# A change to a kernel

A Trainium2 kernel in raw Bass. Each change is traced through the code before it is run; then its result is given, and at the end why.

## The inputs

From the reference program:

~~~python
kernel_name = 'mk_audio_tower_d2_tok_audfeat1024_r4_413e8f'
~~~

The reference program's inputs, by name, type and shape:

~~~text
x: float32 [8, 128, 256]
L0_tok_W: float32 [256, 128]
L0_tok_b: float32 [256]
L0_attn_Wq: float32 [256, 256]
L0_attn_Wk: float32 [256, 256]
L0_attn_Wv: float32 [256, 256]
L0_attn_Wo: float32 [256, 256]
L0_attn_bo: float32 [256]
L0_ffn_gate_w: float32 [8, 256]
L0_ffn_gate_b: float32 [8]
L0_ffn_w1: float32 [8, 256, 1024]
L0_ffn_b1: float32 [8, 1024]
L0_ffn_w2: float32 [8, 1024, 256]
L0_ffn_b2: float32 [8, 256]
L1_attn_ln_gamma: float32 [256]
L1_attn_ln_beta: float32 [256]
L1_attn_Wq: float32 [256, 256]
L1_attn_bq: float32 [256]
L1_attn_Wk: float32 [256, 256]
L1_attn_bk: float32 [256]
L1_attn_Wv: float32 [256, 256]
L1_attn_bv: float32 [256]
L1_attn_Wo: float32 [256, 256]
L1_attn_bo: float32 [256]
L1_attn_mu: float32 [1, 1, 1, 1]
L1_ffn_weight: float32 [256, 256]
L1_ffn_bias: float32 [256]
~~~

## The kernel

This version passes the check below. Parts that the changes do not touch are left out, as marked.

~~~python
from contextlib import ExitStack
import concourse.bass as bass
from concourse import mybir
F32 = mybir.dt.float32
BF16 = mybir.dt.bfloat16
I32 = mybir.dt.int32
U32 = mybir.dt.uint32
U8 = mybir.dt.uint8
U16 = mybir.dt.uint16
ALU = mybir.AluOpType
ACT = mybir.ActivationFunctionType
AX = mybir.AxisListType.X
P = 128
B, C_IN, T = 8, 128, 256
D, HEADS = 256, 16
# ... lines 16 to 18 left out
TOKENS = TILES * P
# ... lines 20 to 22 left out
TOPK = 2
PAIRS = HEADS // 2
MOE_TILES = (TOKENS * TOPK + EXPERTS * (P - 1)) // P
SLOTS = MOE_TILES * P
# ... lines 27 to 37 left out
EARLY = 6
W1_BUFS = 3
EARLY_TILES, EARLY_BATCHES = 8, 5
PREPARED = 112 * 1024
# ... lines 42 to 47 stand in the diff
def wait(eng, sem, count):
    if not (isinstance(count, int) and count <= 0):
        eng.wait_ge(sem, count)
def stages(batch, first, last):
# ... lines 52 to 59 left out
def tower_kernel(nc, a, out):
    with ExitStack() as ctx:
        def sb(name, shape, dt):
            return ctx.enter_context(nc.sbuf_tensor(name, shape, dt))
# ... lines 64 to 66 left out
        ident = sb("ident", [P, P], F32)
# ... lines 68 to 75 left out
        tok_b = sb("tok_b", [P, D], F32)
        bo0 = sb("bo0", [P, D], F32)
        bv1 = sb("bv1", [P, D], F32)
        bo1 = sb("bo1", [P, D], F32)
# ... lines 80 to 85 stand in the diff
        iota8 = sb("iota8", [P, EXPERTS], F32)
        w8s = sb("w8s", [P, 4], F32)
        iota_t = sb("iota_t", [P, MOE_TILES], F32)
        cand = sb("cand", [P, 1], I32)
# ... lines 90 to 100 left out
        passed = sb("passed", [P, MOE_TILES], BF16)
# ... lines 102 to 119 left out
        tile_e = sb("tile_e", [1, MOE_TILES], I32)
        tile_row = sb("tile_row", [1, MOE_TILES], I32)
        tile_c = sb("tile_c", [1, MOE_TILES], I32)
        tile_ef = sb("tile_ef", [1, MOE_TILES], F32)
        tile_16 = sb("tile_16", [1, MOE_TILES], F32)
# ... lines 125 to 189 left out
        stackq1, stackk1 = [carve([HEADS, T], BF16, 2)], [carve([HEADS, T], BF16, 2)]
# ... lines 191 to 233 left out
        psum = ctx.enter_context(nc.psum_tensor("psum", [P, 8, 512], F32))
# ... lines 235 to 247 left out
        names = """w_tok w_heads w_in settle consts ones_done wT_mm wT_done
# ... lines 249 to 253 left out
            w_exp p_step plan_mm p_const place_step zfill bias_done
            tx_mm xtT_done l1_lo l1_hi reluA reluD l2_mm y_ev
            comb_done n_mv n_eps n_rstd n_stat n_xh n_xT_mm n_xT_done n_q_mm n_k_mm n_v_mm
            n_qh n_kh n_qr n_kr n_qm n_km n_ql n_kl n_v_done n_stkq n_stkk set_done
            s1_mm f1_done s2_mm f2_done prodD n_pv n_oa n_ot1 n_rr n_on n_ot2 n_oT n_wo n_hbo n_h3
# ... lines 259 to 263 left out
        y_st = [sem(f"y_st{u}") for u in range(2)]
        o_out = [sem(f"o_out{u}") for u in range(2)]
        y_in = [sem(f"y_in{u}") for u in range(2)]
        S = {n: sem(n) for n in names}
# ... lines 268 to 299 left out
            for e in experts:
                n = eng.value_load(cnt[0:1, e:e + 1], min_val=0, max_val=TOKENS)
                eng.dma_start(xg[bass.ds(n + e * CAP, P), :], zeros[:]).then_inc(S["zfill"], 16)
        EARLY_VALID, EARLY_GRID, EARLY_READ, EARLY_E, EARLY_STEPS = 1, 5, 8, 9, 11
# ... lines 304 to 309 stand in the diff
        ROUNDER = 1.5 * 2.0 ** 20
        W8_STEPS = 11
        SCALE_STEP = 6
        BACK_STEP = SCALE_STEP + 2
# ... lines 314 to 321 left out
        def quantised(dve, link, x, scale, y, e, t):
            link(dve.tensor_scalar(y, x, scale, FP8_MAX, ALU.mult, ALU.min))
            link(dve.tensor_single_scalar(e, y.bitcast(I32), EXPONENT, op=ALU.bitwise_and))
            link(dve.tensor_scalar(e.bitcast(F32), e.bitcast(F32), 2.0 ** -6, ROUNDER, ALU.max, ALU.mult))
            link(dve.scalar_tensor_tensor(out=t, in0=y, scalar=-FP8_MAX, in1=e.bitcast(F32), op0=ALU.max, op1=ALU.add))
        def moe_tiles(iteration):
            for i in range(-3, MOE_TILES):
                iteration(i, i % 2)
        def has(i):
            return 0 <= i < MOE_TILES
# ... lines 332 to 344 left out
        HALF = HC // 2
        with nc.Block() as block:
            @block.sync
            def _(sp):
# ... lines 349 to 361 left out
                for i, name in enumerate(["L1_attn_Wq", "L1_attn_Wk", "L1_attn_Wv", "L1_attn_Wo"]):
                    sp.dma_start(wraw[:, 4 + i], a[name].rearrange("(j p) i -> p j i", p=P)).then_inc(S["w_in"], 16)
                sp.dma_start(graw[0:EXPERTS, :], a["L0_ffn_gate_w"]).then_inc(S["w_in"], 16)
                sp.dma_start(b1raw[0:EXPERTS, :], a["L0_ffn_b1"]).then_inc(S["w_in"], 16)
                for dst, name in ((bv1, "L1_attn_bv"), (bo1, "L1_attn_bo")):
                    spread_row(dst, name, S["w_in"])
                sp.wait_ge(S["consts"], 15)
                sp.wait_ge(S["set_done"], 1)
                sp.dma_start(xg[TOKENS:TOKENS + P, :], zeros[:]).then_inc(S["zfill"], 16)
                sp.dma_start(stackk[SHIFT_ROW:SHIFT_ROW + 1].rearrange("o u h t -> o (u h t)").rearrange("o (a b) -> o a b", b=P),
                             onesb[0:2 * HEADS * QT, :]).then_inc(S["w_in"], 16)
                with nc.allow_non_contiguous_dma(reason="256 scalars each, one per partition"):
                    sp.dma_start(ffn_b[:], a["L1_ffn_bias"].rearrange("(j p) -> p j", p=P)).then_inc(S["w_in"], 16)
                    for i, name in enumerate(["L1_attn_ln_gamma", "L1_attn_ln_beta", "L1_attn_bq", "L1_attn_bk"]):
                        if i < 2:
                            sp.dma_start(cols[:, i, :], a[name].rearrange("(j p) -> p j", p=P)).then_inc(S["w_in"], 16)
                            continue
                        for j in range(DC):
                            sp.dma_start(cols[:, i, j:j + 1], a[name][j * P:(j + 1) * P].rearrange("(h d o) -> d h o", h=HALVES, o=1)
                                         ).then_inc(S["w_in"], 16)
# ... lines 382 to 386 left out
                def spread(b, u, part, which, done, landed):
                    sp.wait_ge(done, b + 1)
# ... lines 389 to 391 left out
                    stack = (stackq, stackk)[which]
# ... lines 393 to 395 left out
                def iteration(b, u, k):
# ... lines 397 to 402 left out
                    if isinstance(b, int) and b == 1:
                        sp.wait_ge(S["wT_mm"], WT_STEPS)
# ... lines 405 to 429 left out
                def spread(b, u, part, which, done, landed):
                    sp.wait_ge(done, b + 1)
                    if part == 0 and which == 0:
                        settled(sp)
                        wait(sp, S["s2_mm"], PAIRS * (b - 1))
                    stack = (stackq1, stackk1)[which]
                    for slot in (Q_SLOTS, K_SLOTS)[which][part]:
                        sp.dma_start(stack[u][DH * slot:DH * (slot + 1)].rearrange("d h t -> d (h t)"),
                                     n_qkp[which][:, part].rearrange("p j t -> p (j t)")).then_inc(landed, 16)
                def tile(i, u):
                    if i == 2:
                        sp.dma_start(w8, a["L1_ffn_weight"].rearrange("(j p) i -> p j i", p=P)).then_inc(S["w8_in"], 16)
                    if i + 3 == EARLY_TILES:
# ... lines 443 to 446 left out
                    if has(i + 3) and i + 3 >= 1:
                        wait(sp, S["tx_mm"], i + 2)
                        load_tile(sp, i + 3)
                        wait(sp, S["l1_hi"], i + 4 - W1_BUFS)
# ... lines 451 to 453 left out
                    if has(i):
                        sp.wait_ge(S["y_ev"], i + 1)
                        sp.dma_start(yg[i * P:(i + 1) * P, :], yt[:, u]).then_inc(y_st[u], 16)
# ... lines 457 to 460 left out
                    if i == 35:
                        spread(0, 0, 1, 0, S["n_qm"], S["n_stkq"])
                        spread(0, 0, 1, 1, S["n_km"], S["n_stkk"])
                    if i == 36:
# ... lines 465 to 471 stand in the diff
                        spread(b + 1, 1 - u, 1, 0, S["n_qm"], S["n_stkq"])
                        spread(b + 1, 1 - u, 1, 1, S["n_km"], S["n_stkk"])
                        spread(b + 1, 1 - u, 2, 0, S["n_ql"], S["n_stkq"])
                        spread(b + 1, 1 - u, 2, 1, S["n_kl"], S["n_stkk"])
# ... lines 476 to 482 left out
            def _(pool):
                pool.memset(ident[:], 0.0).then_inc(S["consts"], 1)
                pool.wait_ge(S["consts"], 1)
                pool.affine_select(out=ident[:], in_=ident[:], compare_op=ALU.not_equal, fill=1.0, base=0,
                                   pattern=[[-1, P]], channel_multiplier=1).then_inc(S["consts"], 1)
                pool.memset(half_exp[:], -0.5).then_inc(S["consts"], 1)
                pool.memset(identb[:], 0.0).then_inc(S["consts"], 1)
                pool.memset(causal[:], 0.0).then_inc(S["consts"], 1)
                pool.memset(before[:], 0.0).then_inc(S["consts"], 1)
                pool.memset(onesb[:], 1.0).then_inc(S["consts"], 1)
                pool.memset(ones_row[:], 1.0).then_inc(S["consts"], 1)
                pool.memset(run[:], 0.0).then_inc(S["consts"], 1)
                pool.iota(iota8[:], pattern=[[1, EXPERTS]], base=0, channel_multiplier=0,
                          allow_small_or_imprecise_dtypes=True).then_inc(S["consts"], 1)
                pool.iota(iota_t[:], pattern=[[1, MOE_TILES]], base=0, channel_multiplier=0,
                          allow_small_or_imprecise_dtypes=True).then_inc(S["consts"], 1)
                pool.iota(cand[:], pattern=[[1, 1]], base=0, channel_multiplier=1).then_inc(S["consts"], 1)
                pool.wait_ge(S["consts"], 12)
                pool.affine_select(out=before[:], in_=before[:], compare_op=ALU.is_ge, fill=1.0, base=0,
                                   pattern=[[-1, P]], channel_multiplier=1).then_inc(S["consts"], 1)
                pool.affine_select(out=identb[:], in_=identb[:], compare_op=ALU.not_equal, fill=1.0, base=0,
                                   pattern=[[-1, P]], channel_multiplier=1).then_inc(S["consts"], 1)
                pool.affine_select(out=causal[:], in_=causal[:], compare_op=ALU.is_ge, fill=NEG, base=0,
                                   pattern=[[-1, P]], channel_multiplier=1).then_inc(S["consts"], 1)
                pool.memset(zeros[:], 0.0).then_inc(S["set_done"], 1)
                pool.dma_start(gate_b[:], row(a["L0_ffn_gate_b"]).to_broadcast([P, EXPERTS])).then_inc(scat[0], 16)
                pool.dma_start(neg_mu[:], a["L1_attn_mu"].rearrange("a b c d -> (a b) (c d)").to_broadcast([P, 1])
                               ).then_inc(scat[1], 16)
                def norm_scale(b, n, got, s_eps, s_rstd):
                    pool.wait_ge(got, QT * (b + 1))
                    settled(pool)
                    pool.tensor_scalar(veps[:, n, :], mv[:, n, :, 1], LN_EPS, None, ALU.add).then_inc(s_eps, 1)
                    pool.wait_ge(s_eps, b + 1)
                    pool.tensor_tensor(rstd[:, n, :], veps[:, n, :], half_exp[:], ALU.pow).then_inc(s_rstd, 1)
                def iteration(b, u, k):
                    if stages(b - 1, 0, LAST):
                        if isinstance(b, int) and b == 1:
                            pool.wait_ge(S["w_in"], LATE_LOADS)
                        pool.wait_ge(S["xh_done"], QT * b)
                        v = h[:, bass.ds((b - 1) * QT, QT), :]
                        pool.tensor_tensor(v, v, bo0[:].rearrange("p (o d) -> p o d", o=1).to_broadcast([P, QT, D]),
                                           ALU.add).then_inc(S["hbo_done"], 1)
# ... lines 525 to 537 left out
                def scale1(b, n, got, s_eps, s_rstd):
# ... lines 539 to 541 left out
                    pool.tensor_scalar(n_veps[:, n, :], n_mom[:, n, :, 1], scale, shift, ALU.mult, ALU.add).then_inc(s_eps, 1)
                    pool.wait_ge(s_eps, b + 1)
                    pool.tensor_tensor(n_rs[:, n, :], n_veps[:, n, :], half_exp[:], ALU.pow).then_inc(s_rstd, 1)
                def gather(b):
                    done = min(EARLY_TILES + 2 * EXPERTS, MOE_TILES) if b == 0 else min(2 * EXPERTS * (b + 1), MOE_TILES)
                    pool.wait_ge(S["place_step"], PLACE_STEPS)
                    for u in range(2):
                        pool.wait_ge(y_st[u], 16 * ((done + 1 - u) // 2))
                    wait(pool, S["comb_done"], 4 * b)
                    for c in range(TOPK):
                        for q in range(QT):
                            pool.indirect_dma_start(
                                out=n_y[:, c, q, :], out_offset=None, in_=yg[0:done * P, :],
                                in_offset=bass.IndirectOffsetOnAxis(ap=pos[:, c, b * QT + q:b * QT + q + 1], axis=0)
                            ).then_inc(y_in[b % 2], 16)
                def iteration(b, u, k):
                    if stages(b - 1, 0, LAST):
                        pool.wait_ge(S["n_xh"], QT * b)
                        v = h[:, bass.ds((b - 1) * QT, QT), :]
                        pool.tensor_tensor(v, v, bo1[:].rearrange("p (o d) -> p o d", o=1).to_broadcast([P, QT, D]),
                                           ALU.add).then_inc(S["n_hbo"], 1)
                    if stages(b + 3, 4, LAST):
                        gather(b + 3)
                    if stages(b + 2, 0, LAST):
                        scale1(b + 2, 0, S["n_mv"], S["n_eps"], S["n_rstd"])
                    if b == 0:
# ... lines 568 to 573 stand in the diff
                gather(2)
                all_batches(iteration)
            @block.scalar
            def _(act):
                def weight_copy(n):
# ... lines 579 to 584 left out
                    act.activation(w, src, ACT.Copy, scale=DH ** -0.5 if n % 4 == 0 else 1.0).then_inc(S["wT_done"], 1)
                def late_copies():
                    for n in range(4, 8):
                        weight_copy(n)
                    act.wait_ge(S["wT_mm"], WT_STEPS)
                    act.copy(gate_wT[:].rearrange("p c e -> p (c e)"), psum[:, 5, 0:DC * EXPERTS]).then_inc(S["wT_done"], 1)
                    act.copy(b1T[:].rearrange("p c e -> p (c e)"), psum[:, 5, P:P + HC * EXPERTS]).then_inc(S["wT_done"], 1)
                    act.wait_ge(S["w_in"], LATE_LOADS)
                    act.mul(cols[:, 2, :], cols[:, 2, :], DH ** -0.5).then_inc(S["wT_done"], 1)
                    act.wait_ge(scat[1], 16)
                    act.mul(neg_mu[:], neg_mu[:], -1.0).then_inc(S["wT_done"], 1)
                act.wait_ge(S["wT_mm"], 1)
                act.activation(tok_wT[:], misc[0][:, 0:D], ACT.Copy, scale=0.5).then_inc(S["wT_done"], 1)
# ... lines 598 to 657 left out
                    act.wait_ge(S["ot2_mm"], B)
                    act.wait_ge(S["wo_mm"], LAST)
                    act.copy(oT.rearrange("p c t -> p (c t)"), turned[:, 1, :]).then_inc(S["oT_done"], 1)
                FIRST = (ACT.Exp, ACT.Sigmoid)
# ... lines 662 to 668 stand in the diff
                    for j in range(DC):
                        ins = act.activation(n_qkp[which][:, 0, j], projected(b, which)[:, j * T:(j + 1) * T], ACT.Identity,
                                             bias=cols[:, 2 + which, j:j + 1])
                    ins.then_inc(done, 1)
                def second_part(b, which, got, done):
                    act.wait_ge(got, b + 1)
                    act.copy(n_qkp[which][:, 1], n_qkr[which]).then_inc(done, 1)
                def turned_x(b, c):
                    act.wait_ge(S["n_xT_mm"], b + 1)
                    wait(act, S["n_v_mm"], b)
                    act.activation(n_xT[:, c], side(b)[:, c * T:(c + 1) * T], ACT.Identity,
                                   scale=cols[:, 0, c:c + 1], bias=cols[:, 1, c:c + 1]).then_inc(S["n_xT_done"], 1)
                def tile(i, u):
                    v = 1 - u
                    if has(i + 1):
                        act.wait_ge(S["bias_done"], i + 2)
                        act.wait_ge(S["l1_lo"], i + 2)
                        wait(act, S["l2_mm"], i)
                        for c in range(HALF):
                            ins = act.activation(hidT[:, v, c, :], psum[:, 2 * v, c * P:(c + 1) * P], ACT.Relu,
                                                 bias=b1c[:, v, c:c + 1])
                        ins.then_inc(S["reluA"], 1)
# ... lines 691 to 694 left out
                    if has(i + 2):
                        act.wait_ge(S["tx_mm"], i + 3)
                        wait(act, S["l1_hi"], i + 1)
# ... lines 698 to 718 left out
                def iteration(b, u, k):
                    v = 1 - u
                    def pass1(p):
                        if stages(b, 0, LAST):
                            act.wait_ge(S["s1_mm"], PAIRS * b + p + 1)
                            if b == 0 and p == 0:
                                act.wait_ge(S["y_ev"], MOE_TILES)
# ... lines 726 to 754 left out
                    if stages(b, 0, LAST):
                        for p in range(PAIRS):
                            act.wait_ge(S["s2_mm"], PAIRS * b + p + 1)
# ... lines 758 to 771 left out
                def rounded(b):
# ... lines 773 to 775 left out
                    for j in range(DC):
                        ins = act.activation(f_o[:, b % 2, j], psum[:, 4 + b % 2, j * T:(j + 1) * T], ACT.Identity,
                                             scale=scale_o, bias=ffn_b[:, j:j + 1])
                    ins.then_inc(S["f_o"], 1)
# ... lines 780 to 790 left out
            def _(dve):
# ... lines 792 to 795 left out
                def candidates():
                    dve.wait_ge(S["consts"], 15)
                    dve.tensor_single_scalar(cand_e[:], cand[:], EXPERTS - 1, op=ALU.bitwise_and).then_inc(S["p_const"], 1)
                    dve.wait_ge(S["p_const"], 1)
                    dve.tensor_copy(cand_f[:, 0:1], cand[:]).then_inc(S["p_const"], 1)
                    dve.tensor_copy(cand_f[:, 1:2], cand_e[:]).then_inc(S["p_const"], 1)
                    dve.wait_ge(S["p_const"], 3)
                    dve.tensor_tensor(cand_min[:], cand_f[:, 0:1], cand_f[:, 1:2], ALU.subtract).then_inc(S["p_const"], 1)
                    dve.wait_ge(S["p_const"], 4)
                    dve.tensor_scalar(cand_min[:], cand_min[:], float(P // EXPERTS), None, ALU.mult).then_inc(S["p_const"], 1)
                    dve.wait_ge(S["p_const"], 5)
                    dve.tensor_tensor(cand_sel[:], iota8[:], cand_f[:, 1:2].to_broadcast([P, EXPERTS]), ALU.is_equal
                                      ).then_inc(S["p_const"], 1)
                    dve.tensor_scalar(cand_full[:], cand_min[:], float(P - 1), None, ALU.add).then_inc(S["p_const"], 1)
                    dve.wait_ge(S["p_const"], 7)
                def split_rest(b, which, first, rest):
                    dve.wait_ge(first, b + 1)
                    dve.tensor_tensor(qkr[which], misc[which].rearrange("p (c t) -> p c t", c=DC), qkp[which][:, 0],
                                      ALU.subtract).then_inc(rest, 1)
                def split_last(b, which, second, last):
                    dve.wait_ge(second, b + 1)
                    dve.tensor_tensor(qkp[which][:, 2], qkr[which], qkp[which][:, 1], ALU.subtract).then_inc(last, 1)
# ... lines 818 to 825 left out
                def normalise(b, n, dst, s_rstd, s_out):
                    dve.wait_ge(s_rstd, b + 1)
                    for q in range(QT):
                        dve.tensor_scalar(dst(q), h[:, one(b * QT + q), :], mv[:, n, q, 0:1], rstd[:, n, q:q + 1],
                                          ALU.subtract, ALU.mult).then_inc(s_out, 1)
                GATE_STEPS = 13
                step = [0]
                def link(g, ins):
                    step[0] += 1
                    ins.then_inc(S["g_step"], 1)
                    dve.wait_ge(S["g_step"], g * GATE_STEPS + step[0])
                def gate_logits(g, bank=misc[1]):
# ... lines 838 to 842 left out
                    ins = dve.tensor_tensor(g_l[:], bank[:, 0:QT * EXPERTS].rearrange("p (q e) -> p q e", q=QT),
# ... lines 844 to 846 left out
                    dve.tensor_tensor(g_l[:], g_l[:], over(g_m[:, 0, :], 2, QE), ALU.subtract).then_inc(S["gl_done"], 1)
                def choose_experts(g):
# ... lines 849 to 854 left out
                    for q in range(QT):
                        ins = dve.max(top[:, q, :], g_p[:, q, :])
                    link(g, ins)
                    settled(dve)
                    for q in range(QT):
                        ins = dve.max_index(topi[:, q, :], top[:, q, :], g_p[:, q, :])
# ... lines 861 to 931 left out
                def iteration(b, u, k):
# ... lines 933 to 980 left out
                    if stages(b + 2, 0, LAST):
# ... lines 982 to 984 left out
                        dve.tensor_scalar(xs, x, ALPHA, None, ALU.mult).then_inc(S["xs_done"], 1)
                        dve.wait_ge(S["xs_done"], b + 3)
                        wait(dve, S["ew_done"], b + 2)
                        dve.tensor_tensor_scan(fw, decay, xs, x[:, 0:1], ALU.mult, ALU.add).then_inc(S["scans_done"], 1)
                        dve.tensor_tensor_scan(bw[:, ::-1], decay, xs[:, ::-1], x[:, T - 1:T], ALU.mult,
                                               ALU.add).then_inc(S["scans_done"], 1)
                        dve.wait_ge(S["scans_done"], 2 * (b + 3))
                        wait(dve, S["tok_mm"], b + 2)
                        dve.tensor_tensor(ew, fw, bw, ALU.add).then_inc(S["ew_done"], 1)
                    if stages(b + 1, 0, LAST):
                        split_last(b + 1, 1, S["km_done"], S["kl_done"])
                    if stages(b - 1, 0, LAST):
# ... lines 997 to 999 left out
                        dve.tensor_tensor(v, misc[1].rearrange("p (q d) -> p q d", q=QT), v, ALU.add).then_inc(S["h1_done"], 1)
# ... lines 1001 to 1005 left out
                    if stages(b + 2, 0, LAST):
                        dve.wait_ge(S["tok_mm"], b + 3)
                        v = h[:, bass.ds((b + 2) * QT, QT), :]
                        dve.tensor_tensor(v, misc[0].rearrange("p (q d) -> p q d", q=QT),
                                          tok_b[:].rearrange("p (o d) -> p o d", o=1).to_broadcast([P, QT, D]),
                                          ALU.add).then_inc(S["h0_done"], 1)
# ... lines 1012 to 1029 left out
                def drain_turned():
# ... lines 1031 to 1034 left out
                    for q in range(QT):
                        dve.wait_ge(S["rr_done"], QT * LAST + q + 1)
                        wait(dve, S["ot2_mm"], LAST)
                        dve.tensor_tensor(onat[:, q].rearrange("p (j h d) -> p h j d", j=DC, d=DH),
                                          o1[:, q, :, 0:DH].rearrange("p (h j) d -> p h j d", j=DC),
                                          rr[:, q, :].rearrange("p (h j o) -> p h j o", j=DC, o=1).to_broadcast([P, HALVES, DC, DH]),
                                          ALU.mult).then_inc(S["on_done"], 1)
                def drain_sum():
# ... lines 1043 to 1045 left out
                    dve.tensor_tensor(v, turned[:, 1, :].rearrange("p (q d) -> p q d", q=QT), v, ALU.add).then_inc(S["h1_done"], 1)
# ... lines 1047 to 1059 left out
                def split_rest(b, which, got, rest):
                    dve.wait_ge(got, b + 1)
                    for j in range(DC):
                        ins = dve.scalar_tensor_tensor(out=n_qkr[which][:, j], in0=projected(b, which)[:, j * T:(j + 1) * T],
                                                       scalar=cols[:, 2 + which, j:j + 1], in1=n_qkp[which][:, 0, j],
                                                       op0=ALU.add, op1=ALU.subtract)
                    ins.then_inc(rest, 1)
                def split_last(b, which, second_part, last):
                    dve.wait_ge(second_part, b + 1)
                    dve.tensor_tensor(n_qkp[which][:, 2], n_qkr[which], n_qkp[which][:, 1], ALU.subtract).then_inc(last, 1)
                def multiply(b, u, p):
                    dve.wait_ge(S["f2_done"], PAIRS * b + p + 1)
                    dve.tensor_tensor(first[:, u, p], first[:, u, p], second[:, p % 4], ALU.mult).then_inc(S["prodD"], 1)
                def combine(b):
                    dve.wait_ge(y_in[b % 2], 64 * (b // 2 + 1))
                    for c in range(TOPK):
                        for q in range(QT):
# ... lines 1077 to 1079 left out
                            dve.scalar_tensor_tensor(out=h[:, n, :], in0=n_y[:, c, q, :], scalar=gates[:, n, c:c + 1],
                                                     in1=h[:, n, :], op0=ALU.mult, op1=ALU.add).then_inc(S["comb_done"], 1)
                    dve.wait_ge(S["comb_done"], 4 * (b + 1))
                def norm1(b):
                    wait(dve, S["n_xT_mm"], b)
                    dve.wait_ge(S["n_rstd"], b + 1)
                    for q in range(QT):
                        dve.tensor_scalar(n_xh[:, q:q + 1, :], h[:, one(b * QT + q), :], n_mom[:, 0, q, 0:1],
                                          n_rs[:, 0, q:q + 1], ALU.subtract, ALU.mult).then_inc(S["n_xh"], 1)
# ... lines 1089 to 1091 left out
                def biased_v(b, u):
                    dve.wait_ge(S["n_v_mm"], b + 1)
                    dve.tensor_tensor(n_vaug[:, u, :, :, 0:DH], side(b).rearrange("p (q h d) -> p q h d", q=QT, h=HEADS),
                                      bv1[:].rearrange("p (o h d) -> p o h d", o=1, h=HEADS).to_broadcast([P, QT, HEADS, DH]),
                                      ALU.add).then_inc(S["n_v_done"], 1)
# ... lines 1097 to 1099 left out
                def chain(ins):
                    steps[0] += 1
                    ins.then_inc(S["w8_step"], 1)
                    dve.wait_ge(S["w8_step"], steps[0])
                placed = [0]
                def settle_place(ins):
                    placed[0] += 1
                    ins.then_inc(S["place_step"], 1)
# ... lines 1108 to 1118 left out
                def slots_before(of, total):
                    settle_place(dve.tensor_tensor(slot_t, slot_b, over(of, 1, SE), ALU.min))
                    settle_place(dve.tensor_reduce(total, slot_t, AX, ALU.add))
                def slot_levels():
                    settle_place(dve.tensor_tensor(slot_b, over(iota8[:], 1, SE), over(slot_f[:, 1], 2, SE), ALU.is_le))
                    settle_place(dve.tensor_tensor(slot_b, slot_b, over(slot_f[:, 0], 2, SE), ALU.add))
                    slots_before(chosen_of[:], slot_s[:, 0])
                def slot_counts():
                    settle_place(dve.tensor_tensor(slot_b, over(iota8[:], 1, SE), over(slot_f[:, 1], 2, SE), ALU.is_lt))
                    settle_place(dve.tensor_tensor(slot_b, slot_b, over(slot_f[:, 0], 2, SE), ALU.add))
                    slots_before(chosen_of[:], slot_s[:, 1])
                    slots_before(tiles_of[:], slot_s[:, 2])
                def tile_slots():
                    kept, total, flag = slot_s[:, 1], slot_s[:, 2], slot_s[:, 0]
                    settle_place(dve.tensor_tensor(flag, flag, kept, ALU.subtract))
                    settle_place(dve.tensor_tensor(total, total, kept, ALU.subtract))
                    settle_place(dve.tensor_scalar(total, total, float(EARLY_TILES), None, ALU.add))
                    settle_place(dve.tensor_tensor(kept, kept, total, ALU.subtract))
                    settle_place(dve.tensor_tensor(kept, kept, flag, ALU.mult))
                    settle_place(dve.tensor_tensor(total, total, kept, ALU.add))
                    settle_place(dve.scalar_tensor_tensor(out=slots, in0=total, scalar=float(P), in1=slot_f[:, 2],
                                                          op0=ALU.mult, op1=ALU.add))
                    assert placed[0] == PLACE_STEPS, placed[0]
# ... lines 1142 to 1145 left out
                def weight_scale():
# ... lines 1147 to 1149 left out
                    chain(dve.reciprocal(w8s[:, 0:1], w8s[:, 1:2]))
                    chain(dve.tensor_scalar(w8s[:, 2:3], w8s[:, 0:1], FP8_MAX, FP8_MAX, ALU.mult, ALU.min))
                    chain(dve.reciprocal(w8s[:, 3:4], w8s[:, 2:3]))
                def weight_rounded():
# ... lines 1154 to 1159 stand in the diff
                        e = expert_of(i + 1)
                        wait(dve, S["reluA"], i)
                        dve.tensor_copy(b1c[:, v, :], b1T[:, :, one(e)].rearrange("p c o -> p (c o)")).then_inc(S["bias_done"], 1)
                        dve.wait_ge(S["bias_done"], i + 2)
                        dve.wait_ge(S["l1_hi"], i + 2)
                        wait(dve, S["l2_mm"], i)
                        for c in range(HALF, HC):
                            ins = dve.tensor_scalar(hidT[:, v, c, :], psum[:, 2 * v + 1, (c - HALF) * P:(c - HALF + 1) * P],
                                                    b1c[:, v, c:c + 1], 0.0, ALU.add, ALU.max)
                        ins.then_inc(S["reluD"], 1)
# ... lines 1170 to 1180 left out
                    if has(i):
                        e = expert_of(i)
                        dve.wait_ge(S["l2_mm"], i + 1)
                        wait(dve, y_st[u], 16 * (i // 2))
                        dve.tensor_tensor(yt[:, u], y_bank, b2r[:, one(e), :].rearrange("p o d -> p (o d)"),
                                          ALU.add).then_inc(S["y_ev"], 1)
# ... lines 1187 to 1193 left out
                        late_valid()
                    if i == 4:
                        late_list()
                    if i == 11:
# ... lines 1198 to 1203 stand in the diff
                        slot_counts()
                    if i == 14:
                        tile_slots()
                    if i == 26:
# ... lines 1208 to 1234 left out
                def iteration(b, u, k):
# ... lines 1236 to 1238 left out
                    if stages(b - 1, 0, LAST):
# ... lines 1240 to 1244 left out
                        for q in range(QT):
                            dve.wait_ge(S["n_rr"], QT * (b - 1) + q + 1)
                            wait(dve, S["n_ot2"], b - 1)
                            dve.tensor_tensor(n_onat[:, q].rearrange("p (j h d) -> p h j d", j=DC, d=DH),
                                              o1[:, q, :, 0:DH].rearrange("p (h j) d -> p h j d", j=DC),
                                              n_rr[:, q, :].rearrange("p (h j o) -> p h j o", j=DC, o=1).to_broadcast([P, HALVES, DC, DH]),
                                              ALU.mult).then_inc(S["n_on"], 1)
# ... lines 1252 to 1263 left out
                    if stages(b - 1, 0, LAST):
# ... lines 1265 to 1267 left out
                        dve.tensor_tensor(hv, misc[0].rearrange("p (q d) -> p q d", q=QT), hv, ALU.add).then_inc(S["n_h3"], 1)
# ... lines 1269 to 1283 left out
                    if stages(b - 1, 0, LAST):
                        dve.wait_ge(S["m_rstd"], b)
                        for q in range(QT):
                            dve.tensor_scalar(x3[:, one((b - 1) * QT + q), :], h[:, one((b - 1) * QT + q), :],
                                              n_mom[:, 1, q, 0:1], n_rs[:, 1, q:q + 1], ALU.subtract,
                                              ALU.mult).then_inc(S["x3_done"], 1)
# ... lines 1290 to 1298 left out
                def settle_scale(ins):
                    q_steps[0] += 1
                    ins.then_inc(S["q_step"], 1)
# ... lines 1302 to 1314 left out
                def quantise(b):
# ... lines 1316 to 1325 left out
                    dve.tensor_tensor(f_q[:, u].rearrange("p q d -> p (q d)"), f_e, f_t, ALU.subtract).then_inc(S["qz_q"], 1)
# ... lines 1327 to 1342 left out
            def _(pe):
                pe.wait_ge(S["w_tok"], 2 * 16)
                pe.wait_ge(S["consts"], 2)
# ... lines 1346 to 1354 left out
                def late_turns():
                    pe.wait_ge(S["w_in"], LATE_LOADS)
                    pe.wait_ge(S["wT_done"], 5)
# ... lines 1358 to 1366 left out
                def turn(bank, src, done):
# ... lines 1368 to 1370 left out
                    mm.then_inc(done, 1)
                def project_rows(bank, w, done):
# ... lines 1373 to 1376 left out
                    mm.then_inc(done, 1)
# ... lines 1378 to 1383 left out
                def scores_for_max(b, u, p):
# ... lines 1385 to 1391 left out
                    for i in range(2):
                        hd = 2 * p + i
# ... lines 1394 to 1401 left out
                def shifted_scores(b, u, p):
# ... lines 1403 to 1406 left out
                    for i in range(2):
                        hd = 2 * p + i
# ... lines 1409 to 1430 left out
                def iteration(b, u, k):
# ... lines 1432 to 1449 left out
                    if isinstance(b, int) and b == 0:
                        late_turns()
                        turned_input()
                        pe.wait_ge(S["wT_done"], WT_STEPS + 3)
                        pe.wait_ge(S["consts"], 15)
# ... lines 1455 to 1481 left out
                    if stages(b + 1, 0, LAST):
                        pe.wait_ge(S["xT_done"], b + 2)
                        if isinstance(b, int) and b == -1:
                            pe.wait_ge(S["wT_done"], 5)
# ... lines 1486 to 1517 left out
                    if stages(b + 2, 0, LAST):
                        pe.wait_ge(S["ew_done"], b + 3)
                        upto(pe, "qr_done", b + 1)
                        if isinstance(b, int) and b == -2:
                            pe.wait_ge(S["wT_done"], 1)
# ... lines 1523 to 1573 left out
                def drain_turned():
                    pe.wait_ge(S["oa_done"], B)
                    for q in range(QT):
                        for g in range(4):
                            mm = pe.transpose(turned[:, q, g * P:(g + 1) * P], oa[:, g, q * P:(q + 1) * P], ident[:])
# ... lines 1579 to 1590 left out
                def late_cands():
                    pe.wait_ge(S["p_step"], GRID_STEP)
                    pe.matmul(plan_cand, onesb[:], passed[:, 0:MOE_TILES - EARLY_TILES], start=True, stop=True
                              ).then_inc(S["plan_mm"], 1)
                def turn(bank, src, done):
                    for c in range(DC):
                        for q in range(QT):
                            mm = pe.transpose(bank[:, c * T + q * P:c * T + (q + 1) * P], src(q, c), ident[:])
                    mm.then_inc(done, 1)
                def project_rows(bank, w, done):
# ... lines 1601 to 1603 left out
                                           start=(c == 0), stop=(c == DC - 1))
                    mm.then_inc(done, 1)
                def project_token_tile(bank, x, w, q):
                    for c in range(DC):
# ... lines 1608 to 1619 stand in the diff
                    products_made(pe, b, 2 * g)
                    products_made(pe, b, 2 * g + 1)
                    if g == 0:
                        pe.wait_ge(S["n_v_done"], b + 1)
                        wait(pe, S["n_on"], QT * b)
                    for kt in range(QT):
                        for i in range(4):
                            mm = pe.matmul(pv_out[32 * i:32 * i + 32, g], n_vaug[:, u, kt, head_of(4 * g + i), :],
                                           first[:, u, 2 * g + i // 2, i % 2, kt * T:(kt + 1) * T],
                                           start=(kt == 0), stop=(kt == QT - 1))
# ... lines 1630 to 1640 left out
                def first_layer(i, v):
# ... lines 1642 to 1652 left out
                    mm.then_inc(S["l1_hi"], 1)
                def tile(i, u):
# ... lines 1655 to 1670 left out
                    if has(i + 2):
                        pe.wait_ge(x_ld[u], 16 * ((i + 2) // 2 + 1))
                        wait(pe, S["xtT_done"], i + 2)
                        for c in range(DC):
                            mm = pe.transpose(x_bank[:, c * P:(c + 1) * P], xt_in[:, u, c * P:(c + 1) * P], ident[:])
                        mm.then_inc(S["tx_mm"], 1)
                    if has(i):
                        if i == W8_TILE + 1:
                            pe.wait_ge(S["w8_step"], 1)
                            pe.transpose(w8_am, w8s[:, 0:1].to_broadcast([P, P]), ident[:]).then_inc(S["w8_mm"], 1)
# ... lines 1681 to 1690 left out
                        if i == EARLY_TILES:
# ... lines 1692 to 1695 left out
                        wait(pe, S["y_ev"], i)
# ... lines 1697 to 1699 left out
                        mm.then_inc(S["l2_mm"], 1)
# ... lines 1701 to 1721 left out
                moe_tiles(tile)
                def iteration(b, u, k):
                    v = 1 - u
                    def pass1(p):
# ... lines 1726 to 1731 stand in the diff
                            if p < 2:
# ... lines 1733 to 1739 stand in the diff
                    if stages(b - 1, 0, LAST):
                        weigh_values(b - 1, v, 2)
                    pass1(1)
                    pass1(2)
# ... lines 1744 to 1750 left out
                    if stages(b - 1, 0, LAST):
                        pe.wait_ge(S["n_oa"], b)
                        for q in range(QT):
                            for g in range(4):
                                mm = pe.transpose(turned[:, q, g * P:(g + 1) * P], n_oa[:, g, q * P:(q + 1) * P], ident[:])
# ... lines 1756 to 1773 left out
                    if stages(b, 0, LAST):
                        for p in range(PAIRS):
                            if p < 2:
# ... lines 1777 to 1783 stand in the diff
                            if p == 6:
                                weigh_values(b, u, 0)
                        weigh_values(b, u, 1)
                all_batches(iteration)
                pe.wait_ge(S["q_step"], 1)
                pe.transpose(psum[:, 0, 0:P], amax_x.to_broadcast([P, P]), ident[:]).then_inc(S["am_mm"], 1)
# ... lines 1790 to 1844 left out
~~~

## The check

Each version is built for the chip and then run in the instruction-level simulator with its race detector on. The run must end, and the outputs must be finite and agree with the reference within bounds. A version can fail by a data race, a semaphore race, a deadlock, NaN or inf, wrong values, a read of memory that it has not written, or a refusal by the build. The simulator fills memory that was never written with NaN and refuses most reads of bytes that still belong to an earlier tile.

## Change 1, to the kernel above

~~~diff
--- before.py
+++ after.py
@@ -42,6 +42,8 @@
 SLOTS6 = 6
 ROWS = SLOTS6 * DH
 SHIFT_ROW = ROWS
+MU_PARTS = 3
+MU_ROWS = ROWS + MU_PARTS
 Q_SLOTS = ((0, 1, 2), (3, 4), (5,))
 K_SLOTS = ((0, 3, 5), (1, 4), (2,))
 HALVES = HEADS // 2
@@ -80,6 +82,8 @@
         ffn_b = sb("ffn_b", [P, DC], F32)
         cols = sb("cols", [P, 4, DC], F32)
         neg_mu = sb("neg_mu", [P, 1], F32)
+        mu_p = sb("mu_p", [P, 2], BF16)
+        mu_r = sb("mu_r", [P, 3], F32)
         ones_row = sb("ones_row", [1, P], F32)
         onesb = sb("onesb", [P, P], BF16)
         before = sb("before", [P, P], BF16)
@@ -304,6 +308,9 @@
         COUNT_STEP, VALID_STEP, GRID_STEP, TILE_E_STEP = 12, 14, 17, 20
         LATE_LOADS = 17 * 16
         WT_STEPS = 10
+        CONST_STEPS = 7
+        MU_STEPS = CONST_STEPS + 7
+        ROW_CONSTS = 15
         PLAN_STEPS = 22
         PLACE_STEPS = 22
         EXPONENT = 0x7F800000
@@ -465,7 +472,17 @@
                         spread(0, 0, 2, 0, S["n_ql"], S["n_stkq"])
                         spread(0, 0, 2, 1, S["n_kl"], S["n_stkk"])
                 moe_tiles(tile)
+                def mu_rows_copied():
+                    sp.wait_ge(S["l2_mm"], MOE_TILES)
+                    sp.wait_ge(S["y_ev"], MOE_TILES)
+                    for u in range(2):
+                        sp.wait_ge(y_st[u], 16 * ((MOE_TILES + 1 - u) // 2))
+                    sp.wait_ge(S["consts"], ROW_CONSTS + 2)
+                    for stack in (stackq1, stackk1):
+                        sp.dma_start(stack[1][ROWS:MU_ROWS], stack[0][ROWS:MU_ROWS]).then_inc(S["w_in"], 16)
                 def iteration(b, u, k):
+                    if b == 0:
+                        mu_rows_copied()
                     if stages(b + 1, 0, LAST):
                         spread(b + 1, 1 - u, 0, 0, S["n_qh"], S["n_stkq"])
                         spread(b + 1, 1 - u, 0, 1, S["n_kh"], S["n_stkk"])
@@ -568,6 +585,12 @@
                         gather(3)
                     if stages(b - 1, 0, LAST):
                         scale1(b - 1, 1, S["m_mv"], S["m_eps"], S["m_rstd"])
+                pool.wait_ge(S["l1_hi"], EARLY_TILES + 2)
+                pool.memset(stackq1[0][ROWS:P], 1.0).then_inc(S["consts"], 1)
+                pool.wait_ge(S["consts"], ROW_CONSTS + 1)
+                pool.wait_ge(S["p_const"], MU_STEPS)
+                pool.tensor_scalar(stackk1[0][ROWS:P], stackq1[0][ROWS:P], mu_r[ROWS:P, 2:3], None, ALU.mult
+                                   ).then_inc(S["consts"], 1)
                 for b in range(2):
                     gather(b)
                     scale1(b, 0, S["n_mv"], S["n_eps"], S["n_rstd"])
@@ -662,7 +685,7 @@
                 def function(out, in_, f):
                     if f == ACT.Exp:
                         return act.activation(out, in_, ACT.Exp)
-                    return act.activation(out, in_, ACT.Sigmoid, bias=neg_mu[:])
+                    return act.activation(out, in_, ACT.Sigmoid)
                 def high(b, which, got, landed, done):
                     act.wait_ge(got, b + 1)
                     wait(act, landed, 16 * SLOTS6 * b)
@@ -1154,6 +1177,23 @@
                     quantised(dve, chain, w8, w8s[:, 2:3], w8, w8e.bitcast(I32), w8)
                     chain(dve.tensor_tensor(w8q, w8, w8e, ALU.subtract))
                     assert steps[0] == W8_STEPS
+                mu_steps = [CONST_STEPS]
+                def mu_link(ins):
+                    mu_steps[0] += 1
+                    ins.then_inc(S["p_const"], 1)
+                    dve.wait_ge(S["p_const"], mu_steps[0])
+                def mu_parts():
+                    dve.wait_ge(S["wT_done"], WT_STEPS + 3)
+                    mu_link(dve.tensor_copy(mu_p[:, 0:1], neg_mu[:]))
+                    mu_link(dve.tensor_tensor(mu_r[:, 0:1], neg_mu[:], mu_p[:, 0:1], ALU.subtract))
+                    mu_link(dve.tensor_copy(mu_p[:, 1:2], mu_r[:, 0:1]))
+                    mu_link(dve.tensor_tensor(mu_r[:, 1:2], mu_r[:, 0:1], mu_p[:, 1:2], ALU.subtract))
+                    mu_link(dve.tensor_tensor(mu_r[:, 2:3], mu_p[:, 0:1], ident[:, ROWS:ROWS + 1], ALU.mult))
+                    mu_link(dve.scalar_tensor_tensor(out=mu_r[:, 2:3], in0=mu_p[:, 1:2], scalar=ident[:, ROWS + 1:ROWS + 2],
+                                                     in1=mu_r[:, 2:3], op0=ALU.mult, op1=ALU.add))
+                    mu_link(dve.scalar_tensor_tensor(out=mu_r[:, 2:3], in0=mu_r[:, 1:2], scalar=ident[:, ROWS + 2:ROWS + 3],
+                                                     in1=mu_r[:, 2:3], op0=ALU.mult, op1=ALU.add))
+                    assert mu_steps[0] == MU_STEPS
                 def tile(i, u):
                     v = 1 - u
                     if has(i + 1):
@@ -1198,6 +1238,8 @@
                         dve.memset(n_vaug[:, :, :, :, DH:32], 1.0).then_inc(S["set_done"], 1)
                         dve.memset(amax[:, 1], 0.0).then_inc(S["set_done"], 1)
                         split_slots()
+                    if i == 7:
+                        mu_parts()
                     if i == 12:
                         slot_levels()
                     if i == 13:
@@ -1608,12 +1650,12 @@
                         mm = pe.matmul(bank[:, q * D:(q + 1) * D], x[:, c, q * P:(q + 1) * P], w1T[:, w, c, :],
                                        start=(c == 0), stop=(c == DC - 1))
                     return mm
-                def scores(b, u, p, done):
+                def scores(b, u, p, done, rows):
                     for i in range(2):
                         hd = 2 * p + i
                         for kt in range(QT):
                             mm = pe.matmul(area[p % 2][:, i, kt * T:(kt + 1) * T],
-                                           stackk1[u][0:ROWS, hd, kt * P:(kt + 1) * P], stackq1[u][0:ROWS, hd, :],
+                                           stackk1[u][0:rows, hd, kt * P:(kt + 1) * P], stackq1[u][0:rows, hd, :],
                                            start=True, stop=True)
                     mm.then_inc(done, 1)
                 def weigh_values(b, u, g):
@@ -1726,6 +1768,9 @@
                         if stages(b, 0, LAST):
                             if b == 0 and p == 0:
                                 pe.wait_ge(S["set_done"], 3)
+                                pe.wait_ge(S["consts"], ROW_CONSTS + 2)
+                            if b == 1 and p == 0:
+                                pe.wait_ge(S["w_in"], LATE_LOADS + 2 * 16)
                             if p == 0:
                                 pe.wait_ge(S["n_stkq"], 16 * SLOTS6 * (b + 1))
                                 pe.wait_ge(S["n_stkk"], 16 * SLOTS6 * (b + 1))
@@ -1733,7 +1778,7 @@
                                 wait(pe, S["f2_done"], PAIRS * b - 1 + p)
                             else:
                                 pe.wait_ge(S["f1_done"], PAIRS * b + p - 1)
-                            scores(b, u, p, S["s1_mm"])
+                            scores(b, u, p, S["s1_mm"], (ROWS, MU_ROWS)[u])
                     if stages(b + 1, 0, LAST):
                         turned_input(b + 1)
                     pass1(0)
@@ -1777,7 +1822,7 @@
                                 pe.wait_ge(S["f1_done"], PAIRS * b + 7 + p)
                             else:
                                 pe.wait_ge(S["f2_done"], PAIRS * b + p - 1)
-                            scores(b, u, p, S["s2_mm"])
+                            scores(b, u, p, S["s2_mm"], (ROWS, MU_ROWS)[v])
                             if 1 <= p <= 5:
                                 idle_product()
                                 idle_product()
~~~

### Trace

1. Hunks, in order.
- Constants `MU_PARTS = 3`, `MU_ROWS = ROWS + 3`. With D = 256 and 16 heads, DH is taken as 16, so ROWS = 96 and MU_ROWS = 99.
- New SBUF tensors `mu_p` [128, 2] bf16 and `mu_r` [128, 3] fp32.
- Constants `CONST_STEPS = 7`, `MU_STEPS = 14`, `ROW_CONSTS = 15`.
- Sync: `mu_rows_copied()` at b == 0 copies rows 96:99 from `stack[0]` to `stack[1]`; waits on `l2_mm`, `y_ev`, `y_st`, `consts`; increments `w_in` twice.
- Pool: memset of `stackq1[0][96:128]`, `tensor_scalar` into `stackk1[0][96:128]`; touches `l1_hi`, `consts`, `p_const`.
- Scalar: Sigmoid loses `bias=neg_mu[:]`.
- Vector: `mu_parts()` writes `mu_p`, `mu_r`; reads `neg_mu`, `ident[:, 96:99]`; called at tile 7.
- PE: `scores` takes `rows`; new waits on `consts` and `w_in`; pass 1 uses `(ROWS, MU_ROWS)[u]`, pass 2 `(ROWS, MU_ROWS)[v]`.

2. Is `consts` 15 before the new Pool code? Count: ident memset 1, select 2, `half_exp` 3, `identb` 4, `causal` 5, `before` 6, `onesb` 7, `ones_row` 8, `run` 9, two iotas 11, `cand` 12, three selects 15. The new memset makes 16 and the `tensor_scalar` 17. Both come after `pool.wait_ge(S["l1_hi"], 10)`. Only Pool increments in the printed lines, so the waits for 16 and 17 each name one instruction.

3. Is `p_const` 7 before `mu_parts`? `candidates()` increments 1, 2, 3, 4, 5, 6, 7 and waits for 7. `mu_link` then waits for 8 to 14, one increment per wait, and the assert sees 14. The call of `candidates()` is left out; its products feed the expert plan used before the tiles. Any further increment of `p_const` would lie in omitted lines.

4. Who writes `neg_mu` before `mu_parts` reads it? The Pool DMA, then `act.mul(neg_mu[:], neg_mu[:], -1.0)`. `wT_done` counts: `tok_wT` 1, weight copies 0 to 7 give 9 (PE waits for 5 after the first four), `gate_wT` 10, `b1T` 11, `cols` 12, `neg_mu` 13. `WT_STEPS + 3` = 13 is the negation itself, so the read is ordered. `ident` was complete at count 2, and Vector waited for 15.

5. Values of `mu_r[:, 2]`: hi = bf16(-mu), rest = -mu - hi, mid = bf16(rest), low = rest - mid. `ident[:, 96]` is 1 only on partition 96, so partition 96 holds hi, 97 mid, 98 low, all others 0. Each same-engine read follows a wait on its writer. All operands start at partition 0, so no two SBUF inputs start in different quadrants. Inputs mix bf16 and fp32; the Trainium skill, "VectorE: DVE Perf Modes", states that the engine computes in fp32 internally.

6. Pool operands: partitions 96 to 127, one quadrant, SBUF only, scalar `mu_r[96:128, 2:3]` on the same partitions. The Trainium skill, "GPSIMD Engine Reference", warns that consecutive Pool instructions are no barrier; `pool.wait_ge(S["consts"], ROW_CONSTS + 1)` stands between memset and read. Result: q rows 96 to 98 are 1, k rows hold hi, mid, low in bf16. A 99-row contraction adds 1·hi + 1·mid + 1·low = -mu to every score, which replaces the removed bias.

7. Do the Pool writes overrun an earlier user of the carved bytes? `stackq1[0]` and `stackk1[0]` are carved from shared space, and until now only rows 0:96 were written, the later parts at tiles 35 and 36. The new write comes at `l1_hi` >= 10, with `EARLY_TILES` = 8. `PREPARED = 112 * 1024` would fit 8 tiles' worth of weights, but the carve layout (lines 125 to 233) is left out, so the earlier owner of those bytes is not shown. `l1_hi` at 10 means PE has finished the first layer of tile 9; the second-layer matmuls of tile 7 precede it if the PE body runs the first layer one tile ahead, which matches `has(i + 1)` on Scalar.

8. Deadlock? Pool waits for `l1_hi` 10 and for Vector's tile 7. Vector's tile 7 needs the PE, Scalar and Sync tile loops up to about tile 10; Sync loads tiles itself through `load_tile`. Pool's next work is `gather(0)`, which needs `place_step` 22 (Vector tile 14) and 24 stored tiles, all later than tile 7. No printed line makes tiles 0 to 10 wait on Pool code placed after the insertion. Sync's new waits need `l2_mm` and `y_ev` at 39 or whatever `MOE_TILES` is, and those depend on the tile loops and on Pool's gathers and `scale1`, not on anything that Sync issues later. `y_st[u]` receives 16 per tile of parity u: with 39 tiles, 20 even and 19 odd, equal to `(39 + 1 - u) // 2`. No cycle forms.

9. The row copy. Source rows are ordered by `consts` >= 17. The destination `stack[1]` rows 96:99 are written after every expert matmul, evacuation and store has finished. That `stack[1]` exists is shown by `spread` writing `stack[u]` with u = 1; the append is left out. `w_in`: 17 loads make 272; the two copies make 304, and PE waits for `LATE_LOADS + 32` = 304, the full count. Earlier waits for 272 by Pool, Scalar and PE happen in layer 0. The new increments follow waits on PE (`l2_mm`), Vector (`y_ev`) and Pool (`consts` 17), and Scalar's wait precedes its `reluA` increments behind `l2_mm`, so no new increment can fill an old wait.

10. Readers. b = 0, u = 0: pass 1 uses 96 rows, pass 2 uses 99 rows of `stack[0]`, after the wait for 17 at p = 0. b = 1, u = 1: pass 1 uses 99 rows of `stack[1]`, after the wait for 304 at p = 0; pass 2 uses 96. b = 7, u = 1 repeats b = 1. `spread` rewrites only rows 0:96, so rows 96:99 persist. If b = 0 meets u = 0, each read has its writer; `spread(0, 0, ...)` confirms that pairing.

11. Does the 99-row pass meet Sigmoid? `FIRST = (ACT.Exp, ACT.Sigmoid)` indexed by u gives Exp in pass 1 for u = 0 (96 rows) and Sigmoid for u = 1 (99 rows). Indexed by v in pass 2 it gives Sigmoid for u = 0, where `(ROWS, MU_ROWS)[v]` is 99. The calls of `function` are left out, but Scalar's iteration defines `v = 1 - u` and the tuple order agrees. In PE's iteration `v = 1 - u` is defined at the top, so the name resolves. The matmul stays `start=True, stop=True` into the same banks, with 99 partitions from 0 on both operands.

12. Weighing. Counts, values and row choice agree on the printed lines, and no fault is certain. The riskiest new access is the early Pool write to rows 96:128 of carved `stackq1[0]` and `stackk1[0]`, guarded by `pool.wait_ge(S["l1_hi"], EARLY_TILES + 2)`; a race with an earlier owner is the main remaining risk, a refused mixed-dtype operand a smaller one. The forecast is a pass.

Verdict before the run: it passes the check (chance of passing: 66 in 100).

### Result

The version failed with a data race.

~~~text
RaceCondition: Serialization hazard (Pool instruction with Q7 core 0 reading SBUF partitions 96-111 then Pool instruction with Q7 core 6 reading SBUF partitions 96-111): the earlier instruction is Pool instruction #97 and engine Pool is only synchronized with Pool instructions through #96 when the current instruction issues; two Q7 cores both reading, or both writing, the same 16 SBUF partitions at the same time can corrupt data and hang the Pool engine (seen on trn2 hardware). Make the Pool engine wait for the earlier instruction's completion before it issues the current one.
Earlier instruction:
I-2050 :  PL TensorScalarPtr wait:S[p_const]>=14 out=[dt.bfloat16@arena_set+7974912:[[82432, 32], [1, 4096]]] in=[dt.bfloat16@arena_set+7970816:[[82432, 32], [1, 4096]], dt.float32@mu_r_set+290:[[3, 32], [1, 1]]] op0=AluOpType.mult reverse0=False op1=AluOpType.bypass reverse1=False apply_transpose=False is_tensor_scalar_addr=False is_scalar_tensor_tensor=False is_tensor_tensor_scan=False negate_second_output=False  update:S[consts]++1
Current instruction:
I-2056 :  PL DMACopy out=[dt.float32@w0T_set:[[2048, 128], [1, 256]]] in=[dt.float32@yg_set:[[256, 3072], [1, 256]], dt.int32@pos_set:[[32, 128], [1, 1]], R[Pool_last_index_2054]] queue=qPoolDynamic mode=Copy oob_is_err=True cce_op=AluOpType.bypass single_packet=False ant_dge_precooked=False  update:S[y_in0]+=16
~~~

## Trying a fix

Pool instruction #97 is the new `tensor_scalar`. Its operands start at partition 96 (`mu_r` offset 290 = 3 * 96 + 2), so its Q7 core 0 reads partitions 96-111. The current instruction is the first `indirect_dma_start` of `gather(0)`. Its `pos` operand starts at partition 0, so core 6 reads 96-111. Pool is synchronized only through #96, the memset, by `pool.wait_ge(S["consts"], ROW_CONSTS + 1)`. The waits in `gather` on `place_step`, `y_st` and `comb_done` do not cover the `tensor_scalar`, whose completion raises `consts` to 17. The slice `[ROWS:P]` set this off by shifting the cores. A repair can make Pool wait for 17 before any later Pool instruction; directly after the `tensor_scalar` covers both gathers and `scale1`. The memset has the same shift, but the wait for 16 already closes it towards later instructions.

~~~diff
--- before.py
+++ after.py
@@ -592,4 +592,5 @@
                 pool.tensor_scalar(stackk1[0][ROWS:P], stackq1[0][ROWS:P], mu_r[ROWS:P, 2:3], None, ALU.mult
                                    ).then_inc(S["consts"], 1)
+                pool.wait_ge(S["consts"], ROW_CONSTS + 2)
                 for b in range(2):
                     gather(b)
~~~

The wait names the completion of the `tensor_scalar`, the 17th count of `consts`, so every later Pool instruction starts after all its cores have finished. It cannot deadlock, since its only producer stands directly before it and needs nothing later from Pool. The run stopped before the layer's batches, so a race in the row copy into `stack[1]`, or a fault in the 99-row scores, could still show. A pass is the likelier outcome. Chance of passing: 80 in 100.

The patched version passed the check.

The run confirms that the message and the failure are gone; the patched version was not run on a chip. The patch cures the fault and keeps all of change 1, giving up only the overlap of the `tensor_scalar` with later Pool instructions. "The waits in `gather` on `place_step`, `y_st` and `comb_done`" names one too many: for b = 0, `wait` emits nothing on `comb_done`. That #96 is the memset is likely, not printed.

## Why change 1 failed

The deciding rule comes from the message: two Pool instructions that are not synchronized must not have different Q7 cores both reading, or both writing, the same 16 partitions. That the bytes differ and both accesses are reads does not clear the pair. `gather` also stands in the passing kernel, where no printed Pool compute starts above partition 0, which likely kept each slice of partitions on one core. The message reports corruption and hangs on trn2.

The trace in hindsight. Step 6 went wrong. It cited that "consecutive Pool instructions are no barrier" and closed on the wait that "stands between memset and read", looking only at the neighbour before the `tensor_scalar`, not at the Pool instruction that follows. It treated the start at partition 96 only as a question of legality. Step 8 reached `gather(0)`, but only for deadlock. The printed code showed the gap: count 17 of `consts` is awaited by Sync and PE, but not by Pool. Seeing the fault also needed two things that the message shows: the read-against-read rule, and that the cores of a Pool compute instruction are counted from its operand's start partition.

Step 12 ranked the carved bytes as the main risk; the patched version keeps `l1_hi` at `EARLY_TILES + 2` and the mixed dtypes, and the check raised neither. Its forecast of a pass did not weigh the Pool pair at all. Step 7's remark on `PREPARED` was a guess.

To carry over. When a change adds a Pool instruction whose operand starts at another partition than those of its Pool neighbours, look both before and after it for a Pool instruction in which a different Q7 core reads, or writes, the same 16 partitions as it does, an indirect DMA's index read included. For each such pair, check that the earlier one's completion is known to Pool before the later one issues; neighbours in which the same core serves those partitions need no wait for this rule. Different bytes and read-only access do not clear the pair.
